# A change to a kernel

A Trainium2 kernel in Tile. Each change is traced through the code before it is run; then its result is given, and at the end why.

## The kernel

This version passes the check below. Parts that the changes do not touch are left out, as marked.

~~~python
# ... lines 1 to 3 stand in the diff
from concourse import mybir
F32 = mybir.dt.float32
F16 = mybir.dt.float16
BF16 = mybir.dt.bfloat16
I32 = mybir.dt.int32
U16 = mybir.dt.uint16
U8 = mybir.dt.uint8
AF = mybir.ActivationFunctionType
ALU = mybir.AluOpType
AX = mybir.AxisListType
PSUM = bass.MemoryType.PSUM
DRAM = bass.MemoryType.DRAM
P = 128
N = 1024
NT = N // P
C = 64
NB = 64
S = N // NB
GC = 8
NG = C // GC
NP = GC // 2
MAGIC = 12582912.0
NEVER = 4000.0
# ... lines 27 to 33 stand in the diff
    in_block = (r >= 0) & (r < 32) & (r // S == k % 2)
    parts = {
        "ident": (k == m),
        "noteye": (k != m),
        "onehot": (k == m) * 1.0 - (k == m + 2),
        "below": (k // S == m // S) & (k % S < m % S),
        "spread": in_block,
        "spread_lo": in_block & (r % S < 8),
        "spread_hi": in_block & (r % S >= 8),
        "gather": (m - 56 == k // 32 + 4 * (k // S % 2)),
        "bucket": np.broadcast_to(np.repeat(np.arange(NB), GC)[None, :], (P, NB * GC)),
        "place": np.broadcast_to(np.arange(N)[None, :], (P, N)),
        "parity": (k % 2 == np.arange(2)[None, :]),
        "bit": 2.0 ** (k % 8),
    }
    at, cols = {}, 0
    for name, a in parts.items():
# ... lines 51 to 60 stand in the diff
            return cp.tile(shape, dtype, name=name)
        c16 = {}
        with tc.tile_pool(name="setup", bufs=1) as sp, \
                tc.tile_pool(name="setup_ps", bufs=1, space=PSUM) as spp:
            tab = sp.tile([P, table.shape[1]], F32, name="tab")
            nc.sync.dma_start(tab, table)
            def part(name):
                a, n = at[name]
                return tab[:, a:a + n]
            for name in ("ident", "noteye", "onehot", "below", "spread", "spread_lo", "spread_hi",
                         "bucket", "place"):
                c16[name] = fixed("c_" + name, [P, at[name][1]], F16)
                nc.vector.tensor_copy(c16[name], part(name))
            ident = fixed("ident32", [P, P], F32)
            nc.vector.tensor_copy(ident, part("ident"))
            gather = fixed("gather32", [P, P], F32)
            nc.vector.tensor_copy(gather, part("gather"))
            parity = fixed("parity", [P, 2], F32)
            nc.vector.tensor_copy(parity, part("parity"))
            bit = fixed("bit", [P, 1], U16)
            nc.vector.tensor_copy(bit, part("bit"))
# ... lines 82 to 93 left out
            w0 = sp.tile([C, C], F32, name="w0")
            nc.sync.dma_start(w0, W0)
            w0t_ps = spp.tile([C, C], F32, name="w0t_ps")
# ... lines 97 to 115 left out
            whi = sp.tile([96, 2, P], F32, name="whi")
            nc.sync.dma_start(whi[:, :, 0:C], Whh.rearrange("(a p) h -> p a h", p=96))
            nc.sync.dma_start(whi[:, :, C:P], Wih.rearrange("(a p) h -> p a h", p=96))
            whi_ps = spp.tile([P, 2, 96], F32, name="whi_ps")
# ... lines 120 to 127 left out
            bi = sp.tile([1, 3 * C], F32, name="bi")
            nc.sync.dma_start(bi, bih[None, :])
            bh = sp.tile([1, 3 * C], F32, name="bh")
# ... lines 131 to 135 left out
            m1 = fixed("m1", [C, P], F32)
            nc.sync.dma_start(m1, M1)
            mb1c = fixed("mb1c", [P, 1], F32)
            nc.sync.dma_start(mb1c, mb1[:, None])
            m2 = fixed("m2", [P, C], F32)
            nc.sync.dma_start(m2, M2)
            mb2r = fixed("mb2r", [1, C], F32)
            nc.sync.dma_start(mb2r, mb2[None, :])
        lt = [fixed(f"lt{i}", [P, 3, 5 * P], BF16) for i in range(2)]
        for t in lt:
            nc.vector.memset(t, 0.0)
        with tc.For_i(0, B, 2) as b:
            with tc.tile_pool(name="pair", bufs=1) as gp:
                VT = [gp.tile([P, NT, N], F16, name=f"VT{g}") for g in range(2)]
                mB = [gp.tile([P, N], F16, name=f"mB{g}") for g in range(2)]
                X = [gp.tile([P, NT, C], F32, name=f"X{g}") for g in range(2)]
                H = gp.tile([P, NT, 2, C], F32, name="H")
# ... lines 153 to 166 stand in the diff
            tc.tile_pool(name="ga", bufs=3) as pa, \
            tc.tile_pool(name="gps", bufs=1, space=PSUM) as ps, \
            tc.tile_pool(name="gps2", bufs=2, space=PSUM) as ps2:
        mu8 = p1.tile([2 * NT, P], U8, name="mu8")
        nc.sync.dma_start(mu8, nodemask[bass.ds(b, 2), :].rearrange("g (t p) -> (g t) p", p=P))
        mf = p1.tile([2 * NT, P], F32, name="mf")
        nc.vector.tensor_copy(mf, mu8)
        mps = ps.tile([P, 2 * NT], F32, name="mps", tag="nm")
        nc.tensor.transpose(mps, mf, ident[:2 * NT, :2 * NT])
        nc.vector.tensor_copy(maskT, mps)
        aug = p1.tile([C + 1, N], F32, name="aug")
        nc.vector.memset(aug[C:C + 1, :], 1.0)
        def neighbours(g):
            AT = p2.tile([P, NT, N], F32, name="AT")
            CN = p1.tile([P, NT, N], F16, name="CN")
            cnt = p2.tile([P, NT], F32, name="cnt")
            for t in range(NT):
                A = pa.tile([P, N], F32, name="A")
# ... lines 185 to 195 left out
                    tp = ps2.tile([P, 4, P], F32, name="tp")
# ... lines 197 to 200 left out
            skip = p2.tile([P, NT], F32, name="skip")
            nc.vector.tensor_scalar(skip, cnt, 0.5, 0.25, op0=ALU.mult, op1=ALU.add)
            nc.vector.tensor_scalar(skip, skip, MAGIC, MAGIC, op0=ALU.add, op1=ALU.subtract)
            dil = p2.tile([P, NT], F32, name="dil")
# ... lines 205 to 225 left out
                nc.vector.tensor_tensor(d, d, c16["ident"], op=ALU.max)
# ... lines 227 to 233 left out
        def small(name):
            return (p2 if name == "h" else p1).tile([P, NT, C], F32, name=name)
        def norm(g, h):
            st = p2.tile([P, NT], F32, name="st")
            nc.vector.tensor_reduce(st, X[g], axis=AX.X, op=ALU.add)
            nc.vector.tensor_scalar(st, st, 1.0 / C, None, op0=ALU.mult)
            xc = small("xc")
            nc.vector.tensor_sub(xc, X[g], st[:, :, None].to_broadcast([P, NT, C]))
            sq = small("sq")
            nc.vector.tensor_mul(sq, xc, xc)
            va = p2.tile([P, NT], F32, name="va")
            nc.vector.tensor_reduce(va, sq, axis=AX.X, op=ALU.add)
            sd = p2.tile([P, NT], F32, name="sd")
            nc.scalar.activation(sd, va, AF.Sqrt, bias=eps, scale=1.0 / C)
            ri = p2.tile([P, NT], F32, name="ri")
            nc.vector.reciprocal(ri, sd)
            nc.vector.scalar_tensor_tensor(h, xc, 0.0, ri[:, :, None].to_broadcast([P, NT, C]),
                                           op0=ALU.max, op1=ALU.mult)
        def by_feature(AT, h, last=None):
            o = ps2.tile([C, N], F32, name="fm")
            for half in range(2):
                hs = slice(half * 512, (half + 1) * 512)
                for j in range(NT):
                    nc.tensor.matmul(o[:, hs], h[:, j, :], AT[:, j, hs], start=j == 0,
                                     stop=last is None and j == NT - 1)
                if last is not None:
                    for t in range(4 * half, 4 * half + 4):
                        nc.tensor.matmul(o[:, t * P:(t + 1) * P], last[:, t, :], ident, start=False,
                                         stop=t == 4 * half + 3)
            return o
        def by_node(lhsT, w):
            o = ps.tile([P, NT, C], F32, name="nm")
            for t in range(NT):
                nc.tensor.matmul(o[:, t, :], lhsT[:, t * P:(t + 1) * P], w, start=True, stop=True)
            return o
        def layers(g, AT):
# ... lines 270 to 272 left out
            aggT = p1.tile([P, N], F32, name="aggT", tag="cat")
# ... lines 274 to 277 left out
            cat = p1.tile([P, N], F32, name="cat")
            fm = ps2.tile([C, N], F32, name="fm")
# ... lines 280 to 282 left out
            fm = ps2.tile([C, N], F32, name="fm")
# ... lines 284 to 292 left out
                gates = ps2.tile([P, 4, 4 * C], F32, name="gates", tag="fm")
# ... lines 294 to 297 left out
                rz = p2.tile([P, 4, 2 * C], F32, name="rz")
# ... lines 299 to 303 left out
                hn = p2.tile([P, 4, C], F32, name="hn")
# ... lines 305 to 309 left out
            norm(g, h)
            t1 = ps.tile([P, NT, C], F32, name="nm")
            for t in range(NT):
                for j in range(NT):
                    nc.tensor.matmul(t1[:, t, :], AT[:, j, t * P:(t + 1) * P], h[:, j, :],
                                     start=j == 0, stop=j == NT - 1)
            t1s = small("t1s")
            nc.scalar.activation(t1s, t1, AF.Copy, scale=k22)
            rest = small("rest")
            nc.vector.tensor_scalar(rest, h, k02, None, op0=ALU.mult)
            nc.vector.scalar_tensor_tensor(rest, t1, kc[:, 1:2], rest, op0=ALU.mult, op1=ALU.add)
            nc.scalar.activation(aug[0:C, :], by_feature(AT, t1s, rest), AF.Copy)
            nc.vector.tensor_add(X[g], X[g], by_node(aug, wca))
            norm(g, H[:, :, g, :])
        for g in range(2):
            nc.scalar.dma_start(X[g], x[bass.ds(b + g, 1), :, :].rearrange("o (t p) f -> p (o t) f", p=P))
# ... lines 326 to 332 stand in the diff
        for t in range(NT):
            nc.tensor.transpose(hp[:, t * P:(t + 1) * P], H[:, t, :, :].rearrange("p g c -> p (g c)"), ident)
        bufs = [p.tile([P, N], F32, name=f"sv{i}") for i in range(2)]
        nc.scalar.activation(bufs[0], hp, AF.Copy)
        def sides(t, flip, width):
            v = t.rearrange("p (n w) -> p n w", w=width)
            hi = v[:, :, width // 2:]
            return v[:, :, :width // 2], hi[:, :, ::-1] if flip else hi
        steps = [(w == 2 ** k, w) for k in range(1, 11) for w in [2 ** i for i in range(k, 0, -1)]]
        taken = p.tile([P, len(steps), N // 2], F16, name="taken")
        for i, (flip, w) in enumerate(steps):
            a, c = sides(bufs[i % 2], flip, w)
            na, nc_ = sides(bufs[(i + 1) % 2], flip, w)
            tk = taken[:, i, :].rearrange("p (n w) -> p n w", w=w // 2)
            nc.vector.tensor_tensor(na, a, c, op=ALU.min)
            nc.vector.tensor_tensor(nc_, a, c, op=ALU.max)
            nc.vector.tensor_tensor(tk, a, c, op=ALU.is_gt)
        nc.sync.dma_start(sorted_v, bufs[len(steps) % 2])
        place = p.tile([P, N], F16, name="place")
        nc.vector.tensor_copy(place, c16["place"])
        for i, (flip, w) in reversed(list(enumerate(steps))):
            a, c = sides(place, flip, w)
            tk = taken[:, i, :].rearrange("p (n w) -> p n w", w=w // 2)
            dl = p.tile([P, N // 2], F16, name="dl", bufs=2)
            d = dl.rearrange("p (n w) -> p n w", w=w // 2)
            nc.vector.tensor_sub(d, c, a)
            nc.vector.tensor_mul(d, d, tk)
            nc.vector.tensor_add(a, a, d)
            nc.vector.tensor_sub(c, c, d)
        rp = ps.tile([P, N], F16, name="rp")
# ... lines 363 to 369 stand in the diff
            tc.tile_pool(name="qagg", bufs=1, space=PSUM) as pagg, \
            tc.tile_pool(name="qr", bufs=1, space=PSUM) as pr, \
            tc.tile_pool(name="qv", bufs=2, space=PSUM) as pv, \
            tc.tile_pool(name="qa", bufs=3, space=PSUM) as ps:
        kq, coef = [], []
        for n, (tau, wt) in enumerate(zip(TAUS, QWEIGHTS)):
            pos = p1.tile([P, N], F32, name="pos")
            nc.vector.tensor_scalar(pos, mB, tau, -tau, op0=ALU.mult, op1=ALU.add)
            fl = p1.tile([P, N], F32, name="fl")
            nc.vector.tensor_scalar(fl, pos, -0.375, MAGIC, op0=ALU.add, op1=ALU.add)
            lo = p1.tile([P, N], F16, name=f"klo{n}")
            nc.vector.tensor_scalar(lo, fl, MAGIC, None, op0=ALU.subtract)
            nc.vector.tensor_sub(pos, pos, lo)
            hi = p1.tile([P, N], F16, name=f"khi{n}")
            nc.vector.scalar_tensor_tensor(hi, pos, 0.0, lo, op0=ALU.is_gt, op1=ALU.add)
            clo = p1.tile([P, N], F16, name=f"clo{n}")
# ... lines 386 to 391 left out
        sh = [P, NT, C]
        ri = p1.tile(sh, I32, name="ri")
        nc.vector.tensor_copy(ri, rk)
        bki = p1.tile(sh, I32, name="bki")
        nc.vector.tensor_scalar(bki, ri, 4, None, op0=ALU.logical_shift_right)
        nc.vector.tensor_scalar(ri, ri, 15, None, op0=ALU.bitwise_and)
# ... lines 398 to 400 left out
        nc.vector.tensor_scalar(bki, ri, 255, None, op0=ALU.bitwise_and)
        blo = p1.tile(sh, F16, name="blo")
        nc.vector.tensor_copy(blo, bki)
        nc.vector.tensor_scalar(bki, ri, 8, None, op0=ALU.logical_shift_right)
# ... lines 405 to 424 left out
            both = p2.tile([P, NP, 2, S], F32, name="both")
# ... lines 426 to 449 left out
        def buckets(counts, q, half):
# ... lines 451 to 453 left out
            G = p1.tile([P, NP, 512], F16, name="G")
            nc.vector.tensor_tensor(G, cums, k, op=ALU.is_le)
            O = p2.tile([P, NP, 512], F16, name="O")
# ... lines 457 to 501 left out
        for gr in range(NG):
            ws, table = prepare(gr)
            for half in range(2):
                counts = count(ws, half)
                for q in range(6):
                    found = buckets(counts, q, half)
                    if waiting is not None:
                        places(*waiting)
                    waiting = (gr, table, q, half, *found)
        places(*waiting)
        zT = p1.tile([P, N], F32, name="zT", tag="pos")
        nc.vector.tensor_copy(zT[0:C, :], agg)
        h1 = p1.tile([P, N], F32, name="h1", tag="fl")
        for half in range(2):
            hs = slice(half * 512, (half + 1) * 512)
            o = ps.tile([P, 512], F32, name="a")
            nc.tensor.matmul(o, m1, zT[0:C, hs], start=True, stop=True)
            nc.scalar.activation(h1[:, hs], o, AF.Relu, bias=mb1c)
        y = ps.tile([P, NT, C], F32, name="y", tag="a")
        for t in range(NT):
            nc.tensor.matmul(y[:, t, :], h1[:, t * P:(t + 1) * P], m2, start=True, stop=False)
            nc.tensor.matmul(y[:, t, :], ones_row, mb2r, start=False, stop=True)
        ym = p1.tile([P, NT, C], F32, name="ym", tag="bki")
        mk = maskT[:, g * NT:(g + 1) * NT]
# ... lines 526 to 531 stand in the diff
def kernel(**inputs):
# ... lines 533 to 548 stand in the diff
~~~

## The check

Each version is built for the chip and then run in the instruction-level simulator with its race detector on. The run must end, and the outputs must be finite and agree with the reference within bounds. A version can fail by a data race, a semaphore race, a deadlock, NaN or inf, wrong values, a read of memory that it has not written, or a refusal by the build. The simulator fills memory that was never written with NaN and refuses most reads of bytes that still belong to an earlier tile. Tile gives a tile its slot at its first write; tiles of one tag take their slots in the order in which the code first writes them, while other ready work may be reordered; a deadlock over slots is found when the kernel is built. The race detector takes semaphore waits and drains, with what follows from them, as order. Queue order serves between TensorE's matmuls and transposes, except in the row-tile case below; on another engine it does not order a compute instruction's write after an earlier compute instruction's read, whatever the distance. It also counts as data races, when nothing orders them, two engines on one PSUM bank and 32-partition quadrant, reads included; two matmuls from different row tiles of one tiling mode into one bank and quadrant; and two Pool instructions in which different Q7 cores both read or both write the same 16 partitions, the cores being counted from each operand's start partition. A wait on an engine's compute instruction covers its earlier compute instructions. Most reads of SBUF or PSUM bytes last written under another tensor's name are refused, padding included.

## Change 1, to the kernel above

~~~diff
--- before.py
+++ after.py
@@ -1,3 +1,6 @@
+import contextlib
+import functools
+import itertools
 import numpy as np
 import concourse.bass as bass
 import concourse.tile as tile
@@ -27,7 +30,574 @@
 TAUS = (0.25, 0.5, 0.75)
 QWEIGHTS = (0.25, 0.5, 0.25)
 EPS = 1e-5
-def constants():
+GG = 4
+GT = GG * NT
+LIST = 24
+BINS = LIST + 1
+W = LIST + 4
+CLASSES = ((1, 25), (2, 15), (3, 13), (4, 12), (4, 10), (5, 9), (4, 8), (4, 7), (5, 6))
+BIG = 1e30
+def batcher(n):
+    full = 1
+    while full < n:
+        full *= 2
+    layers, p = [], 1
+    while p < full:
+        k = p
+        while k >= 1:
+            layer = [(i + j, i + j + k) for j in range(k % p, full - k, 2 * k) for i in range(k)
+                     if (i + j) // (2 * p) == (i + j + k) // (2 * p) and i + j + k < n]
+            if layer:
+                layers.append(layer)
+            k //= 2
+        p *= 2
+    return layers
+def needed(layers, places):
+    live, kept = set(places), []
+    for layer in reversed(layers):
+        k = [(a, b, a in live, b in live) for a, b in layer if a in live or b in live]
+        for a, b, _, _ in k:
+            live |= {a, b}
+        kept.append(k)
+    return kept[::-1]
+def progressions(s):
+    found, top = [], max(s) + 1
+    for st in sorted(s):
+        found.append((frozenset([st]), (st, 0, 1, 0, 1)))
+        for d in range(1, top):
+            run = [st]
+            while run[-1] + d in s:
+                run.append(run[-1] + d)
+                found.append((frozenset(run), (st, 0, 1, d, len(run))))
+                for e in range(d * (len(run) - 1) + 1, top):
+                    both, k = list(run), 1
+                    while all(x + k * e in s for x in run):
+                        both += [x + k * e for x in run]
+                        k += 1
+                        found.append((frozenset(both), (st, e, k, d, len(run))))
+    return found
+@functools.lru_cache(None)
+def covered(s):
+    s, groups = set(s), []
+    while s:
+        best = max(progressions(s), key=lambda r: (len(r[0]), -r[1][1]))
+        groups.append(best)
+        s -= best[0]
+    return groups
+@functools.lru_cache(None)
+def network(n, places, beam=200):
+    states = {(0,) * n: (0, ())}
+    for layer in needed(batcher(n), range(places)):
+        new = {}
+        for buf, (cost, ops) in states.items():
+            classes = {}
+            for a, b, la, lb in layer:
+                classes.setdefault((buf[a], buf[b], la, lb, b - a), []).append(a)
+            groups = [(*c, sorted(g), ap) for c, s in classes.items() for g, ap in covered(tuple(s))]
+            choices = [("lower", "upper", "both") if la and lb else ("min",) if la else ("max",)
+                       for _, _, la, lb, _, _, _ in groups]
+            if 3 ** sum(len(c) > 1 for c in choices) > 243:
+                choices = [[c[min(i, len(c) - 1)] for c in choices] for i in range(3)]
+            else:
+                choices = itertools.product(*choices)
+            for choice in choices:
+                to, made, paid = list(buf), [], cost
+                for (ba, bb, la, lb, d, g, ap), c in zip(groups, choice):
+                    lo, hi = ("min", ap, d, ba, bb), ("max", ap, d, ba, bb)
+                    if c == "lower":
+                        made += [(*lo, 1 - ba), (*hi, bb)]
+                    elif c == "upper":
+                        made += [(*hi, 1 - bb), (*lo, ba)]
+                    elif c == "both":
+                        made += [(*lo, 1 - ba), (*hi, 1 - bb)]
+                    else:
+                        made += [(*lo, ba)] if c == "min" else [(*hi, bb)]
+                    for x in g:
+                        if c in ("lower", "both"):
+                            to[x] = 1 - ba
+                        if c in ("upper", "both"):
+                            to[x + d] = 1 - bb
+                    paid += (2 if la and lb else 1) * (150 + 256 * len(g))
+                if tuple(to) not in new or new[tuple(to)][0] > paid:
+                    new[tuple(to)] = (paid, ops + tuple(made))
+        states = dict(sorted(new.items(), key=lambda s: s[1][0])[:beam])
+    buf, (_, ops) = min(states.items(), key=lambda s: (s[1][0], sum(s[0])))
+    return ops, buf
+def fast_constants():
+    k, m = np.arange(P)[:, None], np.arange(P)[None, :]
+    r = np.arange(-(NT - 1) * P, N)[None, :]
+    half = {
+        "keys": ((N - r) * (r != k)),
+        "before": (k < m),
+        "bins": np.broadcast_to((BINS - 1 - np.arange(BINS))[None, :], (P, BINS)),
+        "shift": np.broadcast_to(np.repeat(P * np.arange(NT), LIST)[None, :], (P, NT * LIST)),
+        "ordinal": np.broadcast_to(1 + np.arange(LIST)[None, :], (P, LIST)),
+    }
+    kmax = max(n for _, n in CLASSES)
+    cap = [n for tiles, n in CLASSES for _ in range(tiles)]
+    whole = {
+        "ident": (k == m),
+        "selfkey": N - (P * np.arange(NT)[None, :] + k),
+        "rowbase": np.broadcast_to(np.repeat(N * (1 + np.arange(GG)), NT)[None, :], (P, GT)),
+        "place": np.broadcast_to(np.repeat(np.arange(kmax), 5)[None, :], (P, 5 * kmax)),
+        "over": np.broadcast_to((1 + np.arange(LIST)[None, :] >= np.array(cap)[:, None])
+                                .reshape(1, GT * LIST), (P, GT * LIST)),
+    }
+    tables = []
+    for parts, dtype in ((half, np.float16), (whole, np.float32)):
+        at, cols = {}, 0
+        for name, a in parts.items():
+            at[name] = (cols, a.shape[1])
+            cols += a.shape[1]
+        tables += [np.concatenate([a.astype(dtype) for a in parts.values()], axis=1), at]
+    return tables
+class Fast:
+    def __init__(self, tc, half, whole, weights):
+        self.tc, self.nc = tc, tc.nc
+        (W0, W1, b1, W2, b2, Wih, bih, Whh, bhh, Wc, K, bc, M1, mb1, M2, mb2) = weights
+        nc = self.nc
+        self.stack = contextlib.ExitStack()
+        pool = lambda name, bufs, **k: self.stack.enter_context(tc.tile_pool(name=name, bufs=bufs, **k))
+        cp = pool("fconst", 1)
+        def fixed(name, shape, dtype):
+            return cp.tile(shape, dtype, name=name)
+        _, at16, _, at32 = fast_constants()
+        c16 = fixed("c16", [P, half.shape[1]], F16)
+        nc.scalar.dma_start(c16, half)
+        c32 = fixed("c32", [P, whole.shape[1]], F32)
+        nc.scalar.dma_start(c32, whole)
+        for at, c in ((at16, c16), (at32, c32)):
+            for name, (a, n) in at.items():
+                setattr(self, name, c[:, a:a + n])
+        ident = self.ident
+        self.ones16 = fixed("ones16", [P, GT * BINS], F16)
+        nc.vector.memset(self.ones16, 1.0)
+        self.ones_row = fixed("ones_row", [1, P], F32)
+        nc.vector.memset(self.ones_row, 1.0)
+        self.eps = fixed("eps", [P, 1], F32)
+        nc.vector.memset(self.eps, EPS)
+        self.over_sum = fixed("over_sum", [P, 16], F32)
+        nc.vector.memset(self.over_sum, 0.0)
+        with tc.tile_pool(name="fsetup", bufs=1) as sp, \
+                tc.tile_pool(name="fsetup_ps", bufs=1, space=PSUM) as spp:
+            w0 = sp.tile([C, C], F32, name="w0")
+            nc.sync.dma_start(w0, W0)
+            w0t_ps = spp.tile([C, C], F32, name="w0t_ps")
+            nc.tensor.transpose(w0t_ps, w0, ident[:C, :C])
+            self.w0t = fixed("w0t", [C, C], F32)
+            nc.vector.tensor_copy(self.w0t, w0t_ps)
+            self.w1 = fixed("w1", [C, C], F32)
+            nc.sync.dma_start(self.w1, W1)
+            self.b1c = fixed("b1c", [C, 1], F32)
+            nc.sync.dma_start(self.b1c, b1[:, None])
+            self.w2a = fixed("w2a", [C + 1, C], F32)
+            nc.sync.dma_start(self.w2a[:C, :], W2)
+            nc.sync.dma_start(self.w2a[C:C + 1, :], b2[None, :])
+            self.wca = fixed("wca", [C + 1, C], F32)
+            nc.sync.dma_start(self.wca[:C, :], Wc)
+            nc.sync.dma_start(self.wca[C:C + 1, :], bc[None, :])
+            self.kc = fixed("kc", [P, 3], F32)
+            nc.sync.dma_start(self.kc, K.rearrange("k o -> o k").to_broadcast([P, 3]))
+            self.k02 = fixed("k02", [P, 1], F32)
+            nc.vector.tensor_sub(self.k02, self.kc[:, 0:1], self.kc[:, 2:3])
+            self.k22 = fixed("k22", [P, 1], F32)
+            nc.vector.tensor_scalar(self.k22, self.kc[:, 2:3], 2.0, None, op0=ALU.mult)
+            whi = sp.tile([96, 2, P], F32, name="whi")
+            nc.sync.dma_start(whi[:, :, 0:C], Whh.rearrange("(a p) h -> p a h", p=96))
+            nc.sync.dma_start(whi[:, :, C:P], Wih.rearrange("(a p) h -> p a h", p=96))
+            whi_ps = spp.tile([P, 2, 96], F32, name="whi_ps")
+            for a in range(2):
+                nc.tensor.transpose(whi_ps[:, a, :], whi[:, a, :], ident[:96, :96])
+            wt = whi_ps.rearrange("p a g -> p (a g)")
+            self.wg = wg = fixed("wg", [P, 4 * C], F32)
+            nc.vector.memset(wg, 0.0)
+            nc.vector.tensor_copy(wg[:, 0:2 * C], wt[:, 0:2 * C])
+            nc.vector.tensor_copy(wg[C:P, 2 * C:3 * C], wt[C:P, 2 * C:3 * C])
+            nc.vector.tensor_copy(wg[0:C, 3 * C:4 * C], wt[0:C, 2 * C:3 * C])
+            bi = sp.tile([1, 3 * C], F32, name="bi")
+            nc.sync.dma_start(bi, bih[None, :])
+            bh = sp.tile([1, 3 * C], F32, name="bh")
+            nc.sync.dma_start(bh, bhh[None, :])
+            self.bg = bg = fixed("bg", [1, 4 * C], F32)
+            nc.vector.tensor_add(bg[:, 0:2 * C], bi[:, 0:2 * C], bh[:, 0:2 * C])
+            nc.vector.tensor_copy(bg[:, 2 * C:3 * C], bi[:, 2 * C:3 * C])
+            nc.vector.tensor_copy(bg[:, 3 * C:4 * C], bh[:, 2 * C:3 * C])
+            self.m1 = fixed("m1", [C, P], F32)
+            nc.sync.dma_start(self.m1, M1)
+            self.mb1c = fixed("mb1c", [P, 1], F32)
+            nc.sync.dma_start(self.mb1c, mb1[:, None])
+            self.m2 = fixed("m2", [P, C], F32)
+            nc.sync.dma_start(self.m2, M2)
+            self.mb2r = fixed("mb2r", [1, C], F32)
+            nc.sync.dma_start(self.mb2r, mb2[None, :])
+        self.pa = pool("fa", 2)
+        self.pat = pool("fat", 2)
+        self.p1 = pool("f1", 1)
+        self.p2 = pool("f2", 2)
+        self.pg = pool("fg", 2)
+        self.ps = pool("fps", 1, space=PSUM)
+        self.ps2 = pool("fps2", 2, space=PSUM)
+        self.pd = pool("fd", 2, space=DRAM)
+    def lists(self, b, g, adj, nodemask, pay, HT, d):
+        nc, p1, p2 = self.nc, self.p1, self.p2
+        cols = slice(g * NT, (g + 1) * NT)
+        AT = self.pat.tile([P, NT, N], F32, name="AT")
+        cand = p2.tile([P, NT, NB], F16, name="cand")
+        L = p2.tile([P, NT, LIST], F16, name="L")
+        sums = p2.tile([P, NT], F32, name="sums")
+        for t in range(NT):
+            A = self.pa.tile([P, N], F32, name="A")
+            nc.sync.dma_start(A, adj[b, t * P:(t + 1) * P, :])
+            key = p2.tile([P, N], F16, name="key")
+            nc.vector.scalar_tensor_tensor(key, A, 0.0, self.keys[:, (NT - 1 - t) * P:(NT - 1 - t) * P + N],
+                                           op0=ALU.is_gt, op1=ALU.mult, accum_out=sums[:, t:t + 1])
+            for s in range(NT):
+                nc.vector.max(out=cand[:, t, 8 * s:8 * s + 8], in_=key[:, s * P:(s + 1) * P])
+            for s in range(LIST // 8):
+                top = L[:, t, 8 * s:8 * s + 8]
+                nc.vector.max(out=top, in_=cand[:, t, :])
+                if s < LIST // 8 - 1:
+                    nc.vector.match_replace(out=cand[:, t, :], in_to_replace=top,
+                                            in_values=cand[:, t, :], imm_value=0.0)
+            for h in range(2):
+                tp = self.ps2.tile([P, 4, P], F32, name="tp")
+                for q in range(4):
+                    j = 4 * h + q
+                    nc.tensor.transpose(tp[:, q, :], A[:, j * P:(j + 1) * P], self.ident)
+                nc.scalar.activation(AT[:, 4 * h:4 * h + 4, t * P:(t + 1) * P], tp, AF.Copy)
+        mu8 = p1.tile([NT, P], U8, name="mu8")
+        nc.sync.dma_start(mu8, nodemask[b, :].rearrange("(t p) -> t p", p=P))
+        mf = p1.tile([NT, P], F32, name="mf")
+        nc.vector.tensor_copy(mf, mu8)
+        mps = self.ps.tile([P, NT], F32, name="mps", tag="nm")
+        nc.tensor.transpose(mps, mf, self.ident[:NT, :NT])
+        nc.vector.tensor_copy(pay[:, cols, LIST + 2], mps)
+        nc.vector.tensor_copy(pay[:, cols, 0], self.selfkey)
+        nc.vector.tensor_copy(pay[:, cols, LIST + 1], self.rowbase[:, cols])
+        def small(name):
+            return p2.tile([P, NT], F32, name=name)
+        def wide(name):
+            return p1.tile([P, NT, LIST], F16, name=name)
+        some = wide("some")
+        nc.vector.tensor_scalar(some, L, 0.0, None, op0=ALU.is_gt)
+        cnt = small("cnt")
+        nc.vector.tensor_reduce(cnt, some, axis=AX.X, op=ALU.add)
+        nc.vector.tensor_copy(d[:, cols], cnt)
+        found = small("found")
+        nc.vector.tensor_reduce(found, L, axis=AX.X, op=ALU.add)
+        nc.vector.tensor_sub(found, sums, found)
+        moved = wide("moved")
+        nc.vector.tensor_mul(moved, some, self.shift.rearrange("p (t k) -> p t k", k=LIST))
+        nc.vector.tensor_sub(L, L, moved)
+        nc.vector.tensor_reduce(self.over_sum[:, b:b + 1], found, axis=AX.X, op=ALU.max)
+        skip = small("skip")
+        nc.vector.tensor_scalar(skip, cnt, 0.5, 0.25, op0=ALU.mult, op1=ALU.add)
+        nc.vector.tensor_scalar(skip, skip, MAGIC, MAGIC, op0=ALU.add, op1=ALU.subtract)
+        dil = small("dil")
+        nc.vector.scalar_tensor_tensor(dil, cnt, 10.0, pay[:, cols, LIST + 2], op0=ALU.is_gt, op1=ALU.mult)
+        nc.vector.scalar_tensor_tensor(skip, skip, NEVER, dil, op0=ALU.subtract, op1=ALU.mult)
+        nc.vector.tensor_scalar(skip, skip, NEVER, None, op0=ALU.add)
+        left = L
+        for i in range(2):
+            if i:
+                nc.vector.tensor_scalar(skip, skip, 2.0, None, op0=ALU.mult)
+            hit = wide("hit")
+            nc.vector.tensor_tensor(hit, self.ordinal.rearrange("p (o k) -> p o k", o=1).to_broadcast([P, NT, LIST]),
+                                    skip[:, :, None].to_broadcast([P, NT, LIST]), op=ALU.is_equal)
+            gone = wide(f"gone{i}")
+            nc.vector.tensor_mul(gone, hit, L)
+            nc.vector.tensor_reduce(HT[:, :, C + i], gone, axis=AX.X, op=ALU.add)
+            rest = pay[:, cols, 1:LIST + 1] if i else wide("left")
+            nc.vector.tensor_sub(rest, left, gone)
+            left = rest
+        return AT
+    def layers(self, b, x, AT, HT, out):
+        nc, p1, p2, ps, ps2 = self.nc, self.p1, self.p2, self.ps, self.ps2
+        ident = self.ident
+        X = p2.tile([P, NT, C], F32, name="X")
+        nc.scalar.dma_start(X, x[b, :, :].rearrange("(t p) f -> p t f", p=P))
+        aug = p1.tile([C + 1, N], F32, name="aug")
+        nc.vector.memset(aug[C:C + 1, :], 1.0)
+        def small(name):
+            tag = {"rest": "xc", "m": "sq", "t1s": "sq"}.get(name, name)
+            return (p2 if name == "h" else p1).tile([P, NT, C], F32, name=name, tag=tag)
+        def norm(h):
+            st = p2.tile([P, NT], F32, name="st")
+            nc.vector.tensor_reduce(st, X, axis=AX.X, op=ALU.add)
+            nc.vector.tensor_scalar(st, st, 1.0 / C, None, op0=ALU.mult)
+            xc = small("xc")
+            nc.vector.tensor_sub(xc, X, st[:, :, None].to_broadcast([P, NT, C]))
+            sq = small("sq")
+            nc.vector.tensor_mul(sq, xc, xc)
+            va = p2.tile([P, NT], F32, name="va")
+            nc.vector.tensor_reduce(va, sq, axis=AX.X, op=ALU.add)
+            sd = p2.tile([P, NT], F32, name="sd")
+            nc.scalar.activation(sd, va, AF.Sqrt, bias=self.eps, scale=1.0 / C)
+            ri = p2.tile([P, NT], F32, name="ri")
+            nc.vector.reciprocal(ri, sd)
+            nc.vector.scalar_tensor_tensor(h, xc, 0.0, ri[:, :, None].to_broadcast([P, NT, C]),
+                                           op0=ALU.max, op1=ALU.mult)
+        def by_feature(h, last=None):
+            o = ps2.tile([C, N], F32, name="fm")
+            for half in range(2):
+                hs = slice(half * 512, (half + 1) * 512)
+                for j in range(NT):
+                    nc.tensor.matmul(o[:, hs], h[:, j, :], AT[:, j, hs], start=j == 0,
+                                     stop=last is None and j == NT - 1)
+                if last is not None:
+                    for t in range(4 * half, 4 * half + 4):
+                        nc.tensor.matmul(o[:, t * P:(t + 1) * P], last[:, t, :], ident, start=False,
+                                         stop=t == 4 * half + 3)
+            return o
+        def by_node(lhsT, w):
+            o = ps.tile([P, NT, C], F32, name="nm")
+            for t in range(NT):
+                nc.tensor.matmul(o[:, t, :], lhsT[:, t * P:(t + 1) * P], w, start=True, stop=True)
+            return o
+        h = small("h")
+        norm(h)
+        fm = by_feature(h)
+        aggT = p1.tile([P, N], F32, name="aggT", tag="cat")
+        nc.scalar.activation(aggT[0:C, :], fm, AF.Copy)
+        nc.vector.tensor_add(X, X, by_node(aggT[0:C, :], self.w0t))
+        h = small("h")
+        norm(h)
+        cat = p1.tile([P, N], F32, name="cat")
+        fm = ps2.tile([C, N], F32, name="fm")
+        for t in range(NT):
+            nc.tensor.transpose(fm[:, t * P:(t + 1) * P], h[:, t, :], ident)
+        nc.vector.tensor_copy(cat[0:C, :], fm)
+        fm = ps2.tile([C, N], F32, name="fm")
+        for half in range(2):
+            hs = slice(half * 512, (half + 1) * 512)
+            nc.tensor.matmul(fm[:, hs], self.w1, cat[0:C, hs], start=True, stop=True)
+        nc.scalar.activation(aug[0:C, :], fm, AF.Relu, bias=self.b1c)
+        m = small("m")
+        nc.scalar.activation(m, by_node(aug, self.w2a), AF.Relu)
+        nc.scalar.activation(cat[C:P, :], by_feature(m), AF.Relu)
+        for half in range(2):
+            ts = slice(4 * half, 4 * half + 4)
+            gates = ps2.tile([P, 4, 4 * C], F32, name="gates", tag="fm")
+            for t in range(4):
+                i = 4 * half + t
+                nc.tensor.matmul(gates[:, t, :], cat[:, i * P:(i + 1) * P], self.wg, start=True, stop=False)
+                nc.tensor.matmul(gates[:, t, :], self.ones_row, self.bg, start=False, stop=True)
+            rz = p1.tile([P, 4, 2 * C], F32, name="rz")
+            nc.scalar.activation(rz, gates[:, :, 0:2 * C], AF.Sigmoid)
+            n = p1.tile([P, 4, C], F32, name="n")
+            nc.vector.tensor_mul(n, rz[:, :, 0:C], gates[:, :, 3 * C:4 * C])
+            nc.vector.tensor_add(n, n, gates[:, :, 2 * C:3 * C])
+            nc.scalar.activation(n, n, AF.Tanh)
+            hn = p1.tile([P, 4, C], F32, name="hn")
+            nc.vector.tensor_sub(hn, h[:, ts, :], n)
+            nc.vector.tensor_mul(hn, hn, rz[:, :, C:2 * C])
+            nc.vector.tensor_add(hn, hn, n)
+            nc.vector.tensor_add(X[:, ts, :], X[:, ts, :], hn)
+        h = small("h")
+        norm(h)
+        t1 = ps.tile([P, NT, C], F32, name="nm")
+        for t in range(NT):
+            for j in range(NT):
+                nc.tensor.matmul(t1[:, t, :], AT[:, j, t * P:(t + 1) * P], h[:, j, :],
+                                 start=j == 0, stop=j == NT - 1)
+        t1s = small("t1s")
+        nc.scalar.activation(t1s, t1, AF.Copy, scale=self.k22)
+        rest = small("rest")
+        nc.vector.tensor_scalar(rest, h, self.k02, None, op0=ALU.mult)
+        nc.vector.scalar_tensor_tensor(rest, t1, self.kc[:, 1:2], rest, op0=ALU.mult, op1=ALU.add)
+        nc.scalar.activation(aug[0:C, :], by_feature(t1s, rest), AF.Copy)
+        nc.vector.tensor_add(X, X, by_node(aug, self.wca))
+        norm(HT[:, :, 0:C])
+        nc.scalar.dma_start(out[b * N:(b + 1) * N, :].rearrange("(t p) f -> p t f", p=P), X)
+    def positions(self, d, pay, gi, b0):
+        nc, p1, p2 = self.nc, self.p1, self.p2
+        sh = [P, GT, BINS]
+        one = p1.tile(sh, F16, name="one")
+        nc.vector.tensor_tensor(one, d[:, :, None].to_broadcast(sh),
+                                self.bins.rearrange("p (o k) -> p o k", o=1).to_broadcast(sh), op=ALU.is_equal)
+        flat = one.rearrange("p q k -> p (q k)")
+        parts = []
+        for lhs in (self.before, self.ones16[:, 0:P]):
+            o = self.ps2.tile([P, 2, 512], F32, name="cnts", tag="fm")
+            for h in range(2):
+                nc.tensor.matmul(o[:, h, 0:GT * BINS // 2], lhs,
+                                 flat[:, h * GT * BINS // 2:(h + 1) * GT * BINS // 2], start=True, stop=True)
+            parts.append(o)
+        within = p1.tile(sh, F32, name="within")
+        totals = p1.tile([P, BINS, GT], F32, name="totals")
+        before = p1.tile([P, BINS, GT], F32, name="sofar")
+        for h in range(2):
+            qs = slice(h * GT // 2, (h + 1) * GT // 2)
+            for to, o in ((within[:, qs, :], parts[0]), (totals[:, :, qs].rearrange("p k q -> p q k"), parts[1])):
+                nc.scalar.activation(to, o[:, h, 0:GT * BINS // 2].rearrange("p (q k) -> p q k", k=BINS), AF.Copy)
+        nc.vector.tensor_tensor_scan(before.rearrange("p k q -> p (k q)"), self.ones16,
+                                     totals.rearrange("p k q -> p (k q)"), 0.0, op0=ALU.mult, op1=ALU.add)
+        nc.vector.tensor_sub(before, before, totals)
+        nc.vector.tensor_add(within, within, before.rearrange("p k q -> p q k"))
+        nc.vector.tensor_mul(within, within, one)
+        at = p2.tile([P, GT], I32, name="at")
+        placef = p2.tile([P, GT], F32, name="placef")
+        nc.vector.tensor_reduce(placef, within, axis=AX.X, op=ALU.add)
+        nc.vector.tensor_copy(at, placef)
+        sorted_pay = self.pd.tile([GG * N, W], F32, name="sorted_pay")
+        for q in range(GT):
+            nc.gpsimd.indirect_dma_start(
+                out=sorted_pay, out_offset=bass.IndirectOffsetOnAxis(ap=at[:, q:q + 1], axis=0),
+                in_=pay[:, q, :], in_offset=None)
+        PS = p1.tile([P, GT, W], F32, name="PS")
+        nc.sync.dma_start(PS, sorted_pay.rearrange("(s p) w -> p s w", p=P))
+        idx = p1.tile([P, GT, LIST + 1], I32, name="idx")
+        nc.vector.scalar_tensor_tensor(idx, PS[:, :, 0:LIST + 1], -1.0,
+                                       PS[:, :, LIST + 1:LIST + 2].to_broadcast([P, GT, LIST + 1]),
+                                       op0=ALU.mult, op1=ALU.add)
+        to = p2.tile([P, GT], I32, name="to")
+        nc.vector.tensor_scalar(to, idx[:, :, 0], float(b0 * N), None, op0=ALU.add)
+        junk = p1.tile([P, GT, LIST], F32, name="junk", tag="within")
+        nc.vector.scalar_tensor_tensor(junk, PS[:, :, 1:LIST + 1], 0.0,
+                                       self.over.rearrange("p (q k) -> p q k", k=LIST),
+                                       op0=ALU.is_gt, op1=ALU.mult)
+        nc.vector.tensor_reduce(self.over_sum[:, 12 + gi:13 + gi], junk, axis=AX.XY, op=ALU.max)
+        return PS, idx, to
+    def quantiles(self, PS, idx, to, table, out):
+        nc = self.nc
+        first = 0
+        for tiles, n in CLASSES:
+            self.quantile_class(first, tiles, n, PS, idx, to, table, out)
+            first += tiles
+    def quantile_class(self, s0, T, n, PS, idx, to, table, out):
+        nc, p1, p2 = self.nc, self.p1, self.p2
+        ss = slice(s0, s0 + T)
+        R = C + 2
+        G = self.pg.tile([P, n, T, R], F32, name="G")
+        for t in range(T):
+            for k in range(n):
+                nc.gpsimd.indirect_dma_start(
+                    out=G[:, k, t, :], out_offset=None, in_=table,
+                    in_offset=bass.IndirectOffsetOnAxis(ap=idx[:, s0 + t, k:k + 1], axis=0))
+        sk = PS[:, ss, 0]
+        hits = p1.tile([P, n, T, 2], F32, name="hits")
+        for i in range(2):
+            nc.vector.tensor_tensor(hits[:, :, :, i], G[:, :, :, C + i],
+                                    sk[:, None, :].to_broadcast([P, n, T]), op=ALU.is_equal)
+        bad = p1.tile([P, n, T], F32, name="bad")
+        nc.vector.tensor_add(bad, hits[:, :, :, 0], hits[:, :, :, 1])
+        nc.vector.scalar_tensor_tensor(bad, PS[:, ss, 0:n].rearrange("p t k -> p k t"), 0.0, bad,
+                                       op0=ALU.is_equal, op1=ALU.add)
+        good = p1.tile([P, n, T], F32, name="good")
+        nc.vector.tensor_scalar(good, bad, 0.0, None, op0=ALU.is_equal)
+        m = p2.tile([P, T], F32, name="m_")
+        nc.vector.tensor_reduce(m, good.rearrange("p k t -> p t k"), axis=AX.X, op=ALU.add)
+        bufs = [p1.tile([P, n, T * C], F32, name=f"buf{i}") for i in range(2)]
+        nc.vector.scalar_tensor_tensor(
+            bufs[0].rearrange("p k (t c) -> p (k t) c", c=C),
+            bad.rearrange("p k t -> p (k t)")[:, :, None].to_broadcast([P, n * T, C]), BIG,
+            G[:, :, :, 0:C].rearrange("p k t c -> p (k t) c"), op0=ALU.mult, op1=ALU.add)
+        coef = p1.tile([P, n, T], F32, name="coef")
+        places = 1
+        for i, (tau, wt) in enumerate(zip(TAUS, QWEIGHTS)):
+            pos = p2.tile([P, T], F32, name="pos")
+            nc.vector.tensor_scalar(pos, m, tau, -tau, op0=ALU.mult, op1=ALU.add)
+            off = p1.tile([P, n, T], F32, name="off")
+            nc.vector.tensor_tensor(off, self.place.rearrange("p (k t) -> p k t", t=5)[:, 0:n, 0:T],
+                                    pos[:, None, :].to_broadcast([P, n, T]), op=ALU.subtract)
+            nc.vector.scalar_tensor_tensor(off, off, -1.0, off, op0=ALU.mult, op1=ALU.max)
+            nc.vector.tensor_scalar(off, off, -wt, wt, op0=ALU.mult, op1=ALU.add)
+            if i == 0:
+                nc.vector.tensor_scalar(coef, off, 0.0, None, op0=ALU.max)
+            else:
+                nc.vector.scalar_tensor_tensor(coef, off, 0.0, coef, op0=ALU.max, op1=ALU.add)
+            places = max(places, int(np.ceil(tau * (n - 1))) + 1)
+        def side(which, at, ap):
+            st, d1, n1, d2, n2 = ap
+            st += at
+            v = bufs[which]
+            if n2 == 1:
+                return v[:, st, :]
+            inner = lambda s: v[:, s:s + d2 * (n2 - 1) + 1:d2, :]
+            if n1 == 1:
+                return inner(st)
+            whole = v[:, st:st + d1 * n1, :] if st + d1 * n1 <= n else None
+            if whole is None:
+                return None
+            return whole.rearrange("p (a b) c -> p a b c", b=d1)[:, :, 0:d2 * (n2 - 1) + 1:d2, :]
+        ops, where = network(n, places)
+        for op, ap, dist, ba, bb, bo in ops:
+            f = ALU.min if op == "min" else ALU.max
+            o = (bo, 0 if op == "min" else dist)
+            aps = [side(ba, 0, ap), side(bb, dist, ap), side(*o, ap)]
+            if any(v is None for v in aps):
+                st, d1, n1, d2, n2 = ap
+                for i in range(n1):
+                    one = (st + i * d1, 0, 1, d2, n2)
+                    nc.vector.tensor_tensor(side(*o, one), side(ba, 0, one), side(bb, dist, one), op=f)
+            else:
+                nc.vector.tensor_tensor(aps[2], aps[0], aps[1], op=f)
+        k = 0
+        while k < places:
+            e = k
+            while e < places and where[e] == where[k]:
+                e += 1
+            v = bufs[where[k]][:, k:e, :].rearrange("p k (t c) -> p (k t) c", c=C)
+            nc.vector.tensor_mul(v, v, coef[:, k:e, :].rearrange("p k t -> p (k t)")[:, :, None]
+                                 .to_broadcast([P, (e - k) * T, C]))
+            k = e
+        cols = T * P
+        zp = self.ps2.tile([C, N], F32, name="zp", tag="fm")
+        for t in range(T):
+            o = zp[:, t * P:(t + 1) * P]
+            nc.tensor.matmul(o, G[:, 0, t, 0:C], self.ident, start=True, stop=False)
+            for k in range(places):
+                nc.tensor.matmul(o, bufs[where[k]][:, k, t * C:(t + 1) * C], self.ident, start=False,
+                                 stop=k == places - 1)
+        z = p1.tile([C, 5 * P], F32, name="z")
+        nc.scalar.activation(z[:, 0:cols], zp[:, 0:cols], AF.Copy)
+        hp = self.ps2.tile([P, N], F32, name="hp", tag="fm")
+        for a in range(0, cols, 512):
+            e = min(a + 512, cols)
+            nc.tensor.matmul(hp[:, a:e], self.m1, z[:, a:e], start=True, stop=True)
+        h1 = p1.tile([P, 5 * P], F32, name="h1")
+        nc.scalar.activation(h1[:, 0:cols], hp[:, 0:cols], AF.Relu, bias=self.mb1c)
+        y = self.ps.tile([P, 5, C], F32, name="y")
+        for t in range(T):
+            nc.tensor.matmul(y[:, t, :], h1[:, t * P:(t + 1) * P], self.m2, start=True, stop=False)
+            nc.tensor.matmul(y[:, t, :], self.ones_row, self.mb2r, start=False, stop=True)
+        ym = p2.tile([P, 5, C], F32, name="ym")
+        nc.vector.tensor_mul(ym[:, 0:T, :], y[:, 0:T, :],
+                             PS[:, ss, LIST + 2:LIST + 3].to_broadcast([P, T, C]))
+        for t in range(T):
+            nc.gpsimd.indirect_dma_start(
+                out=out, out_offset=bass.IndirectOffsetOnAxis(ap=to[:, s0 + t:s0 + t + 1], axis=0),
+                in_=ym[:, t, :], in_offset=None, compute_op=ALU.add)
+    def run(self, x, adj, nodemask, out):
+        nc, B = self.nc, x.shape[0]
+        for gi in range(B // GG):
+            pay = self.p1.tile([P, GT, W], F32, name="pay")
+            d = self.p2.tile([P, GT], F32, name="d")
+            table = self.pd.tile([GG * N + 1, C + 2], F32, name="table")
+            last = self.p2.tile([1, C + 2], F32, name="last")
+            nc.vector.memset(last, 0.0)
+            nc.sync.dma_start(table[GG * N:GG * N + 1, :], last)
+            for g in range(GG):
+                b = gi * GG + g
+                HT = self.p2.tile([P, NT, C + 2], F32, name="HT")
+                AT = self.lists(b, g, adj, nodemask, pay, HT, d)
+                self.layers(b, x, AT, HT, out)
+                nc.sync.dma_start(table[g * N:(g + 1) * N, :].rearrange("(t p) c -> p t c", p=P), HT)
+            PS, idx, to = self.positions(d, pay, gi, gi * GG)
+            self.quantiles(PS, idx, to, table, out)
+    def found_over(self):
+        nc = self.nc
+        any_ = self.p1.tile([P, 1], F32, name="any")
+        nc.vector.tensor_reduce(any_, self.over_sum, axis=AX.X, op=ALU.max)
+        nc.vector.tensor_scalar(any_, any_, 0.0, None, op0=ALU.is_gt)
+        o = self.ps.tile([P, 1], F32, name="anys", tag="nm")
+        ones = self.p1.tile([P, P], F32, name="ones_any")
+        nc.vector.memset(ones, 1.0)
+        nc.tensor.matmul(o, ones, any_, start=True, stop=True)
+        flag = self.p1.tile([1, 1], I32, name="flag")
+        nc.vector.tensor_copy(flag, o[0:1, :])
+        return nc.values_load(flag[0:1, 0:1], min_val=0, max_val=P)
+def general_constants():
     k = np.arange(P)[:, None]
     m = np.arange(P)[None, :]
     r = np.arange(224)[None, :] - 96
@@ -51,10 +621,10 @@
         at[name] = (cols, a.shape[1])
         cols += a.shape[1]
     return np.concatenate([a.astype(np.float32) for a in parts.values()], axis=1), at
-def gnn_kernel(tc, x, adj, nodemask, W0, W1, b1, W2, b2, Wih, bih, Whh, bhh, Wc, K, bc,
+def general_kernel(tc, x, adj, nodemask, W0, W1, b1, W2, b2, Wih, bih, Whh, bhh, Wc, K, bc,
                M1, mb1, M2, mb2, table, out):
     nc = tc.nc
-    _, at = constants()
+    _, at = general_constants()
     B = x.shape[0]
     with tc.tile_pool(name="const", bufs=1) as cp, tc.tile_pool(name="dram", bufs=2, space=DRAM) as dp:
         def fixed(name, shape, dtype):
@@ -153,14 +723,14 @@
                 maskT = gp.tile([P, 2 * NT], F32, name="maskT")
                 rank = gp.tile([P, NT, 2, C], F16, name="rank")
                 sorted_v = dp.tile([P, N], F32, name="sorted_v")
-                graph_layers(tc, b, x, adj, nodemask, VT, mB, X, H, maskT, c16, ident, ones16,
+                general_layers(tc, b, x, adj, nodemask, VT, mB, X, H, maskT, c16, ident, ones16,
                              ones_row, eps, w0t, w1, b1c, w2a, wca, kc, k02, k22, wg, bg)
-                sort_channels(tc, H, rank, sorted_v, c16, ident)
+                general_sort(tc, H, rank, sorted_v, c16, ident)
                 for g in range(2):
-                    quantile_layer(tc, b, g, VT[g], mB[g], X[g], H, maskT, rank, sorted_v, lt, c16,
+                    general_quantiles(tc, b, g, VT[g], mB[g], X[g], H, maskT, rank, sorted_v, lt, c16,
                                    ident, gather, parity, bit, bucket16, minus16, ones_row, one_i,
                                    m1, mb1c, m2, mb2r, out)
-def graph_layers(tc, b, x, adj, nodemask, VT, mB, X, H, maskT, c16, ident, ones16, ones_row, eps,
+def general_layers(tc, b, x, adj, nodemask, VT, mB, X, H, maskT, c16, ident, ones16, ones_row, eps,
                  w0t, w1, b1c, w2a, wca, kc, k02, k22, wg, bg):
     nc = tc.nc
     with tc.tile_pool(name="g1", bufs=1) as p1, tc.tile_pool(name="g2", bufs=2) as p2, \
@@ -326,7 +896,7 @@
         ATs = [neighbours(g) for g in range(2)]
         for g in range(2):
             layers(g, ATs[g])
-def sort_channels(tc, H, rank, sorted_v, c16, ident):
+def general_sort(tc, H, rank, sorted_v, c16, ident):
     nc = tc.nc
     with tc.tile_pool(name="so", bufs=1) as p, tc.tile_pool(name="sops", bufs=1, space=PSUM) as ps:
         hp = ps.tile([P, N], F32, name="hp")
@@ -363,7 +933,7 @@
         for t in range(NT):
             nc.tensor.transpose(rp[:, t * P:(t + 1) * P], place[:, t * P:(t + 1) * P], c16["ident"])
         nc.vector.tensor_copy(rank.rearrange("p t g c -> p (t g c)"), rp)
-def quantile_layer(tc, b, g, VT, mB, X, H, maskT, rank, sorted_v, lt, c16, ident, gather, parity, bit,
+def general_quantiles(tc, b, g, VT, mB, X, H, maskT, rank, sorted_v, lt, c16, ident, gather, parity, bit,
                    bucket16, minus16, ones_row, one_i, m1, mb1c, m2, mb2r, out):
     nc = tc.nc
     with tc.tile_pool(name="q1", bufs=1) as p1, tc.tile_pool(name="q2", bufs=2) as p2, \
@@ -526,6 +1096,14 @@
         nc.vector.tensor_mul(ym, y, mk[:, :, None].to_broadcast([P, NT, C]))
         nc.vector.tensor_add(ym, ym, X)
         nc.sync.dma_start(out[bass.ds(b + g, 1), :, :].rearrange("o (t p) f -> p (o t) f", p=P), ym)
+def gnn_kernel(tc, given, table, half, whole, out):
+    x, adj, nodemask, *weights = given
+    fast = Fast(tc, half, whole, weights)
+    with fast.stack:
+        fast.run(x, adj, nodemask, out.rearrange("b n c -> (b n) c"))
+        over = fast.found_over()
+    with tc.If(over > 0):
+        general_kernel(tc, *given, table, out)
 _INS = ["x", "adj", "nodemask", "L0_gnn_W", "L1_gnn_W1", "L1_gnn_b1", "L1_gnn_W2", "L1_gnn_b2",
         "L1_gnn_W_ih", "L1_gnn_b_ih", "L1_gnn_W_hh", "L1_gnn_b_hh", "L2_gnn_weight", "L2_gnn_K",
         "L2_gnn_bias", "L3_gnn_W1", "L3_gnn_b1", "L3_gnn_W2", "L3_gnn_b2"]
@@ -533,16 +1111,18 @@
     import concourse.bacc as bacc
     from concourse.bass_utils import run_bass_kernel_spmd
     nc = bacc.Bacc("TRN2", target_bir_lowering=False, num_devices=1)
+    half, _, whole, _ = fast_constants()
     arrays, args = {}, []
     given = [(name, np.ascontiguousarray(inputs[name])) for name in _INS]
-    for name, a in given + [("table", constants()[0])]:
+    for name, a in given + [("table", general_constants()[0]), ("half", half), ("whole", whole)]:
         if a.dtype == np.bool_:
             a = a.view(np.uint8)
         arrays[f"in_{name}"] = a
         args.append(nc.dram_tensor(f"in_{name}", a.shape, mybir.dt.from_np(a.dtype), kind="ExternalInput").ap())
     shape = arrays["in_x"].shape
-    args.append(nc.dram_tensor("out", shape, F32, kind="ExternalOutput").ap())
+    out = nc.dram_tensor("out", shape, F32, kind="ExternalOutput").ap()
+    *given, table, half, whole = args
     with tile.TileContext(nc) as tc:
-        gnn_kernel(tc, *args)
+        gnn_kernel(tc, given, table, half, whole, out)
     r = run_bass_kernel_spmd(nc, [arrays], core_ids=[0])
     return r.results[0]["out"]
~~~

### Trace

1. The diff, hunk by hunk.
- Imports: `contextlib`, `functools`, `itertools`.
- New host helpers (`batcher`, `network`, `fast_constants`) and class `Fast`: SBUF pools `fconst`, `fa`, `fat`, `f1`, `f2`, `fg`; PSUM pools `fps` (1 buf), `fps2` (2 bufs); DRAM pool `fd` with `table`, `sorted_pay`; indirect DMAs on GpSimd.
- Renames of the old functions to `general_*`.
- `gnn_kernel` runs the fast path, closes `fast.stack`, and runs the old kernel under `tc.If(over > 0)`.
- `kernel` adds the inputs `half` and `whole`.

2. PSUM banks. `fps` holds tag `nm` (largest `[P, NT, C]` fp32 = 2048 B, 1 bank) and `y` (5·64·4 = 1280 B, 1 bank). `fps2` holds `tp` (2048 B, 1 bank × 2) and `fm` (4096 B, 2 banks × 2). The sum is 1+1+2+4 = 8 of 8. `fsetup_ps` closes before these pools open. In `positions` both `cnts` tiles are live at once under `fm`, which has 2 slots. The banks fit exactly.

3. SBUF space, bytes per partition, each tile padded to 32.
- `fconst`: `c16` has 1920+128+25+192+24 = 2289 columns, 4608 B; `c32` has 128+8+32+125+768 = 1061 columns, 4256 B; `ones16` 1600; weights and small tiles about 5100. Total about 15600.
- `fa` 2·4096 = 8192. `fat` 2·32768 = 65536. `fg`: largest n·T is 4·12 = 48, 48·66·4 = 12672, twice 25344.
- `f2`, one buffer: `cand` 1024, `L` 384, `key` 2048, `X` 2048, `h` 2048, `HT` 2112, `ym` 1280, `last` 288, `at`/`placef`/`to`/`d` 512, ten small tiles 320: 12064, twice 24128.
- `f1`: six `wide` tiles 2304, `mu8`+`mf` 640, `aug` 4096, `xc`+`sq` 4096, `cat` 4096, `rz`/`n`/`hn` 4096, `one` 1600, `within`/`totals`/`sofar` 9600, `PS` 3584, `idx` 3200, `pay` 3584, `hits`/`bad`/`good`/`coef`/`off` 1152, `buf0`+`buf1` 24576, `z`+`h1` 5120, final tiles 576: 72320.
- Total about 211100 B against about 208 KiB = 212992 B, the usable figure in the Trainium skill's page "SBUF — State Buffer". The margin is about 1900 B. It fits narrowly.

4. Shared tags in `layers`. `rest` takes tag `xc`, whose last reader is the final instruction of the preceding `norm`. `m` and `t1s` take `sq`, last read by the `va` reduce. `cat` follows `aggT`, last read by `by_node(aggT[0:C, :], self.w0t)`. `junk` follows `within`, last read by the `placef` reduce. Each slot is freed by work that does not need the new tile, so no cycle forms.

5. Who writes the columns of `pay`? The tile is `[P, GT, W]` with `W = LIST + 4 = 28`, columns 0 to 27. The writers, all in `lists`, per graph `cols = slice(g*8, g*8+8)`:
- `pay[:, cols, LIST + 2]`, column 26, from `mps`.
- `pay[:, cols, 0]`, from `selfkey`.
- `pay[:, cols, LIST + 1]`, column 25, from `rowbase`.
- `pay[:, cols, 1:LIST + 1]`, columns 1 to 24, when `i == 1`.

For g = 0 to 3 these cover q = 0 to 31 and columns 0 to 26. Column 27 has no writer, and `run` has no memset of `pay` after `pay = self.p1.tile([P, GT, W], F32, name="pay")`.

6. Who reads column 27? `positions` issues `in_=pay[:, q, :]` for q = 0 to 31, all 28 columns, 112 B per row. At gi = 0, q = 0 the DMA reads bytes 108 to 111 of the row on all 128 partitions. No instruction wrote them under the name `pay`. They either were never written, or hold what a `fsetup` tile (`w0`, `whi`, `bi`, `bh`) left, if the slot lies over that closed pool. The column travels to `sorted_pay` and then to `PS`. The readers of `PS` take column 0, `0:n`, `0:LIST + 1`, `1:LIST + 1`, 25 and 26, so column 27 reaches no arithmetic and no output. The read itself happens on every schedule and is a read of memory the kernel has not written.

7. Does anything fail earlier, in `lists`? `keys[:, (7-t)·128 : +1024]` starts at r = −128t, so column c holds N − c + 128t and is zero at c = 128t + k, the node itself. The values reach 1024+896 = 1920, exact in fp16. `L - moved` returns N − c, in 1 to 1024. `cand[:, t, :]` is filled by 8 `max` calls of 8 columns, and `L[:, t, :]` by 3. `sums` and `found` are fp32 and equal when the list holds every neighbour. `over_sum[:, b]` and `[:, 12 + gi]` need B ≤ 12 to stay apart; B is not printed. All these reads have writers.

8. `HT` and `table`. Columns 64 and 65 come from the two `gone` reduces, columns 0 to 63 from `norm(HT[:, :, 0:C])`. Rows 0 to 4095 of `table` come from four DMAs, row 4096 from `last`. The index is `rowbase − key`: for g = 0, node 5, 1024 − 1019 = 5; an empty key gives (g+1)·1024, at most 4096, in bounds, and `bad` masks it with `BIG`.

9. Is `sorted_pay` filled whole? `placef` is the count of nodes in earlier bins, earlier q in the same bin, and earlier partitions (`before`, k < m). With `d` in 0 to 24 every node matches one of 25 bins, so the places are a permutation of 0 to 4095. The `cnts` matmuls write 400 columns, one bank per `h`, and the copies read the same 400. Every row is written once, each with the stray column 27.

10. Quantile classes. The tile counts sum to 1+2+3+4+4+5+4+4+5 = 32 = `GT`. `bufs[1]` positions are read only after `network` moves them there. `BIG·coef`: `coef` is zero beyond place m−1, and 3e30·0 is finite. In `zp`, group t ends before group t+1 starts with `start=True`, so no open sum loses its bits. `hp` splits at 512 for 640 columns, along the bank edge. The accumulating scatter to `out` uses unique `to` and comes after the store of `X` to the same tensor, for which Tile draws the dependency.

11. Operands. `accum_out` on `scalar_tensor_tensor`, I32 outputs of float arithmetic, `AX.XY` and `values_load` before pools close are new; the Trainium skill does not say whether the builder takes them. The vector operations with a PSUM input have only one such input. No GpSimd instruction touches PSUM.

12. Weighing. The one fault shown by the printed lines is column 27 of `pay`, read by the first scatter of gi = 0 on every schedule. A refusal for SBUF space would come earlier, but the sum in step 3 is under the limit by about 1900 B. If the stray column is only filled with NaN and carried along unused, the run could end clean. The forecast is a failure by the read of unwritten bytes of `pay`.

Verdict before the run: it reads memory that it has not written, or goes out of bounds (chance of passing: 30 in 100).

### Result

The version read memory that it had not written, or went out of bounds.

~~~text
RuntimeError: Attempt to read data for sbuf tensor pay_150 (id: 30) accessed memory that's partially uninitialized
~~~

## Trying a fix

Step 6 already found this fault: `pay_150` is its tile `pay`, `id: 30` is the tensor's number, and "partially uninitialized" fits the single unwritten column 27. No reader needs that column, so `W` should end at the mask, column 26, without a filling write.

~~~diff
--- before.py
+++ after.py
@@ -35,5 +35,5 @@
 LIST = 24
 BINS = LIST + 1
-W = LIST + 4
+W = LIST + 3
 CLASSES = ((1, 25), (2, 15), (3, 13), (4, 12), (4, 10), (5, 9), (4, 8), (4, 7), (5, 6))
 BIG = 1e30
~~~

With `W` at 27, the four writers in `lists` fill columns 0 to 26 for all 32 q, so each scatter reads written bytes. `pay`, `sorted_pay` and `PS` shrink together, and `pay` and `PS` save 128 B per partition each. Rows become 108 B, still whole fp32 elements. The gathers, the sorting network, the accumulating scatter and the branch ran after the old stop or were never reached, so a hidden second fault is the main risk. Chance of passing: 77 in 100.

The patched version passed the check.

The run confirms that `W = LIST + 3` leaves no unwritten column for the row copies, and that what the check ran of the rest passes; it was not run on a chip. The message of the pass does not show whether the branch under `tc.If(over > 0)` was taken, so the pass need not cover `general_kernel` as it runs. The patch cures the fault for the check by removing the column itself. It adds no order and gives up only the unused spare column.

## Why change 1 failed

The check refuses most reads of bytes that the kernel has not written, a DMA's source included, even when the value is never used. Nothing of the kind stood here before the change: `pay` and the scatter that moves its whole rows both came with it.

By the code a chip would not be harmed (not run): the stray column is only copied to `sorted_pay` and `PS`, and no instruction computes on it.

On a chip. Only the checker objects to this; by the code and the pages no harm to the result on a chip follows (not run).

The trace in hindsight. The forecast was right, and steps 5 and 6 decided it; both hold. One count in step 3 is false: `f2` has eleven small tiles, not ten (`sums`, `cnt`, `found`, `skip`, `dil`, `st`, `va`, `sd`, `ri`, `m_`, `pos`), which adds 64 B over two buffers and stays within the margin of that step.

The failing version got as far as a run, so the build had accepted the space total of step 3, which rested on rounded figures for the weights, and the operands listed in step 11. The doubt of step 12, that the column might be carried along as NaN to a clean end, is closed by the refusal. Step 7 left B open, and step 10 rested on Tile ordering the scatter after the store of `X`; the patched version keeps those lines and passed the check, which shows no fault there but does not give B.

To carry over. When a change builds a record tile column by column and then reads whole rows, by DMA or on an engine, list the writer of every column against the declared width. A spare column that nothing uses is still read by a full-row copy.
